# A change to a kernel

A Trainium2 kernel in raw Bass. Each change is traced through the code before it is run; then its result is given, and at the end why.

## The inputs

From the reference program:

~~~python
kernel_name = 'mk_decoder_postln_d1_seqx_r8_eb86b8'
~~~

The reference program's inputs, by name, type and shape:

~~~text
x: float32 [8, 128, 512]
ctx_4096: float32 [8, 128, 512]
mask_1x1xSxS2_ff0: float32 [1, 1, 128, 128]
L0_attn_w_in: float32 [1284, 512]
L0_attn_conv_w: float32 [768, 4]
L0_attn_conv_b: float32 [768]
L0_attn_A_log: float32 [4]
L0_attn_D: float32 [4]
L0_attn_dt_bias: float32 [4]
L0_attn_w_out: float32 [512, 512]
L0_attn_ln1_w: float32 [512]
L0_attn_ln2_w: float32 [512]
L0_attn_gate_w: float32 [1792, 512]
L0_attn_up_w: float32 [1792, 512]
L0_attn_down_w: float32 [512, 1792]
L0_xattn_Wq: float32 [4096, 512]
L0_xattn_Wk: float32 [1024, 512]
L0_xattn_Wv: float32 [1024, 512]
L0_xattn_Wo: float32 [512, 4096]
L0_xattn_q_norm_w: float32 [128]
L0_xattn_k_norm_w: float32 [128]
L0_ffn_router_w: float32 [4, 512]
L0_ffn_A: float32 [4, 16, 512]
L0_ffn_B: float32 [4, 512, 16]
~~~

## The kernel

This version passes the check below. Parts that the changes do not touch are left out, as marked.

~~~python
from contextlib import ExitStack
import concourse.bass as bass
from concourse import mybir
B, L, DM = 8, 128, 512
P = 128
KT = DM // P
HALF = 4
NTOK = HALF * L
NH, DSTATE, DCONV = 4, 128, 4
NCONV = 6
NPIECE = NCONV + NH
INTER = 1792
MLP_IT = INTER // (2 * P)
GROUPS, GH, HD = 8, 4, 128
NE, RANK = 4, 16
EPS = 1e-5
LORA_SCALE = 4.0
ATANH_TERMS = 8
def build_program(nc, x, ctx_t, mask, consts, fold_in, chan, rows, w_dt, w_in, w_out, w_gu, w_dn,
# ... lines 20 to 25 left out
    X = mybir.AxisListType.X
    ctx = ExitStack()
    with ctx:
        def sb(where, name, shape, dt=fp32):
            return where.enter_context(nc.sbuf_tensor(name, shape, dt))
        def sem(name):
            return ctx.enter_context(nc.semaphore(name))
# ... lines 33 to 36 left out
        res = sb(ctx, "res", [P, B, DM])
# ... lines 38 to 46 left out
        xn = sb(ctx, "xn", [P, 2, DM])
        junk = sb(ctx, "junk", [P, DM], bf16)
        stat = sb(ctx, "stat", [P, 32])
        var = sb(ctx, "var", [P, 48])
        rstd = sb(ctx, "rstd", [P, 48])
        lnb = sb(ctx, "lnb", [P, B])
        bst = sb(ctx, "bst", [P, 2, 6])
        mv = sb(ctx, "mv", [P, 48, 2])
        with ExitStack() as m:
            row_sb = sb(m, "row_sb", [P, 2 * DM + 3 * NH])
# ... lines 57 to 62 left out
            dt_sb = sb(m, "dt_sb", [P, B * NH])
# ... lines 64 to 70 left out
            zt = sb(m, "zt", [P, NH, B * L])
# ... lines 72 to 78 left out
        ctx_hi = sb(ctx, "ctx_hi", [P, KT, B * L], f32r)
        ctx_lo = sb(ctx, "ctx_lo", [P, KT, B * L], f32r)
        with ExitStack() as m:
            h_hi = sb(m, "h_hi", [P, 2, B * L], f32r)
            h_lo = sb(m, "h_lo", [P, 2, B * L], f32r)
            sg = sb(m, "sg", [P, 2, NTOK])
            hb = sb(m, "hb", [P, 2, NTOK])
            xre = sb(m, "xre", [P, B, DM])
        with ExitStack() as m:
# ... lines 88 to 99 left out
            qv = sb(m, "qv", [P, 2 * GH, HALF])
            qr = sb(m, "qr", [P, 2 * GH, HALF])
            nmax = sb(m, "nmax", [P, 2, GH])
            psum_ = sb(m, "psum_", [P, 2, GH])
            prec = sb(m, "prec", [P, 2, GH])
            ra_sb = sb(m, "ra_sb", [P, KT, NE + NE * RANK])
# ... lines 106 to 113 stand in the diff
            gsum = sb(m, "gsum", [P, B])
            midt = sb(m, "midt", [NE * RANK, B, P])
            mr = sb(m, "mr", [P, B])
            fold = sb(m, "fold", [P, P])
            qpart = sb(m, "qpart", [P, 2, GH * 16])
            with ExitStack() as early:
                q2 = sb(early, "q2", [P, 2, NTOK])
                q2t = sb(early, "q2t", [P, NTOK])
            x2t = sb(m, "x2t", [P, 2, KT, P])
            mid = sb(m, "mid", [P, B, NE, RANK])
        bank = [ctx.enter_context(nc.psum_tensor(f"bank{i}", [P, 512], fp32)) for i in range(8)]
        ld_x = [sem(f"ld_x{b}") for b in range(B)]
# ... lines 126 to 137 left out
        n_ssq, n_var, n_rstd, n_x = sem("n_ssq"), sem("n_var"), sem("n_rstd"), sem("n_x")
        n_t, n_hi, n_lo, n_bn, n_mv = sem("n_t"), sem("n_hi"), sem("n_lo"), sem("n_bn"), sem("n_mv")
        n_b, vlo_done = sem("n_b"), sem("vlo_done")
# ... lines 141 to 171 left out
        kt_mm, kt_ev = sem("kt_mm"), sem("kt_ev")
        s_mm, s_done, max_done, p_exp, p_rec, p_norm = (sem("s_mm"), sem("s_done"), sem("max_done"),
                                                        sem("p_exp"), sem("p_rec"), sem("p_norm"))
        pt_mm, pthi_done, ptlo_done = sem("pt_mm"), sem("pthi_done"), sem("ptlo_done")
        pv_mm, othi_done, otlo_done = sem("pv_mm"), sem("othi_done"), sem("otlo_done")
        d_mm, d_add = sem("d_mm"), sem("d_add")
# ... lines 178 to 183 stand in the diff
        WKV_COL = 0
        WQ_COL = [1024, 1536, 3072, 3584]
        OUT_BANK = [6, 6, 6, 6, 6, 7, 6, 7]
# ... lines 187 to 192 stand in the diff
            return raw_b[:, (p - 4) * 512:(p - 3) * 512] if 4 <= p < 8 else raw_a[:, p % 8 * 512:(p % 8 + 1) * 512]
        @block.sync
        def _(sp_eng):
            def load_x(b):
                sp_eng.dma_start(res[:, b, :], x[b]).then_inc(ld_x[b], 16)
            def load_win(p):
# ... lines 199 to 203 left out
            sp_eng.dma_start(row_sb[:, 0:DM], rows[0:DM].partition_broadcast(P)).then_inc(ld_small[1], 16)
# ... lines 205 to 210 left out
            sp_eng.dma_start(row_sb[:, DM:], rows[DM:].partition_broadcast(P)).then_inc(ld_small[5], 16)
# ... lines 212 to 246 left out
            sp_eng.wait_ge(n_x, 16)
# ... lines 248 to 264 left out
            sp_eng.wait_ge(n_x, 24)
            sp_eng.dma_start(mask_sb[:, :], mask).then_inc(ld_small[4], 16)
            sp_eng.dma_start(ra_sb[:, :, :], w_ra).then_inc(ld_lora[0], 16)
            sp_eng.dma_start(bl_sb[:, :], w_b).then_inc(ld_lora[1], 16)
# ... lines 269 to 280 left out
            for b in range(B):
                sp_eng.wait_ge(n_x, 33 + b)
                sp_eng.dma_start(out[b], res[:, b, :]).then_inc(st_out, 16)
            sp_eng.wait_ge(st_out, 16 * B)
        @block.tensor
        def _(pe):
            mm = nc.tensor.matmul
# ... lines 288 to 291 left out
            def norm_t(i, banks):
                pe.wait_ge(n_x, i + 1)
# ... lines 294 to 333 left out
            def ssm1(b):
# ... lines 335 to 342 left out
                mm(bank[2][:, :], strict, md[:, b % 2, :, :], start=True, stop=True).then_inc(cum_mm, 1)
                if b >= 2:
                    pe.wait_ge(att_done, b - 1)
                mm(bank[3 + b % 2][:, :], xbc[:, n, 1, tok], xbc[:, n, 2:6, tok], start=True, stop=True).then_inc(sc_mm, 1)
            def ssm2(b):
# ... lines 348 to 351 left out
                mm(bank[5][:, :], xtok[:, b % 2, :], att[:, :, :], start=True, stop=True).then_inc(y_mm, 1)
# ... lines 353 to 459 left out
            def mlp_step(c):
                first, last = (isinstance(c, int) and c == x for x in (0, MLP_IT - 1))
# ... lines 462 to 507 left out
            def qs_step(g, n):
# ... lines 509 to 512 left out
                mm(bank[7][:, 0:GH * 16], fold[:, :], qpart[:, n, :], start=True, stop=True).then_inc(qs_mm, 1)
# ... lines 514 to 519 left out
            def s_step(g, jj):
# ... lines 521 to 524 left out
                if not (isinstance(g, int) and t_i == 0):
                    pe.wait_ge(s_done, t_i)
# ... lines 527 to 531 left out
            def pt_step(g, jj):
                t_i = 8 * g + jj
                pe.wait_ge(p_norm, t_i + 1)
                if not (isinstance(g, int) and t_i == 0):
                    pe.wait_ge(ptlo_done, t_i)
                for h in range(GH):
                    t = nc.tensor.transpose(bank[4][:, h * L:(h + 1) * L], pb[:, jj % 2, h, :], ident)
                t.then_inc(pt_mm, 1)
            def pv_step(g, jj):
                t_i = 8 * g + jj
                pe.wait_ge(ptlo_done, t_i + 1)
                if not (isinstance(g, int) and t_i == 0):
                    pe.wait_ge(otlo_done, t_i)
# ... lines 545 to 547 left out
            def d_step(g, jj):
                t_i = 8 * g + jj
                pe.wait_ge(otlo_done, t_i + 1)
                if not (isinstance(g, int) and t_i == 0):
                    pe.wait_ge(d_add, t_i)
                for h in range(GH):
                    hs = slice(h * L, (h + 1) * L)
                    c0 = WO_COL[h]
                    if jj == 0:
                        pe.wait_ge(wo_l, 4 * g + h + 1)
                    t = mm3(bank[6][:, :], ot_hi[:, hs], ot_lo[:, hs], w_hi[:, c0:c0 + 512],
                            w_lo[:, c0:c0 + 512], h == 0, h == GH - 1)
                t.then_inc(d_mm, 1)
            def slot(g, jj, lead=True, before=True):
# ... lines 562 to 568 left out
                else:
                    kt_step(pg, pn)
                    if lead:
                        q_step(g + 1, n, 0)
                s_step(*((g, jj + 1) if j < 3 else (pg, 4 * pn)))
                pt_step(g, jj)
                if before:
                    d_step(*((g, jj - 1) if jj else (g - 1, 7)))
# ... lines 577 to 588 left out
            mm(bank[7][:, 0:48], fold[:, :], qpart[:, 0, 0:48], start=True, stop=True).then_inc(qsa_mm, 1)
# ... lines 590 to 592 left out
            mm(bank[7][:, 48:64], fold[:, :], qpart[:, 0, 48:64], start=True, stop=True).then_inc(qs_mm, 1)
            s_step(0, 0)
            slot(0, 0, before=False)
            with pe.Fori(0, GROUPS - 1) as g:
                for jj in range(1, 8):
                    slot(g, jj)
                slot(g + 1, 0)
            def lora_in(b):
# ... lines 601 to 609 stand in the diff
                pe.wait_ge(n_x, i + 1)
                if i >= 26:
                    pe.wait_ge(f_x2t, i - 25)
                for k in range(KT):
                    t = nc.tensor.transpose(tb[i % 2][:, k * P:(k + 1) * P], res[:, i - 24, k * P:(k + 1) * P],
                                            ident)
# ... lines 616 to 647 stand in the diff
                slot(last, jj, lead=False)
            pe.wait_ge(kt_ev, 2 * GROUPS)
# ... lines 650 to 670 stand in the diff
            A = nc.scalar.activation
            def square(i):
                if i < 8:
                    act.wait_ge(ld_x[i], 16)
                else:
                    act.wait_ge(o_add, i - 7)
                if i >= 1:
                    act.wait_ge(n_ssq, i)
                A(junk[:, :], res[:, i % 8, :], ACT.Square, accum_out=stat[:, i:i + 1]).then_inc(n_ssq, 1)
            def norm_hi(i, banks):
                act.wait_ge(n_t, i + 1)
                b = i % 8
                A(act_hi[:, :, b * L:(b + 1) * L], banks[i % 2][:, :].rearrange("p (k n) -> p k n", k=KT),
                  ACT.Copy).then_inc(n_hi, 1)
            def win_hi(p):
                act.wait_ge(ld_win[p % 8], 16 * (p // 8 + 1))
                A(w_hi[:, p * 512:(p + 1) * 512], mamba_raw(p), ACT.Copy).then_inc(win_h, 1)
# ... lines 688 to 695 left out
            A(wdt_hi[:, :], wdt_raw[:, :], ACT.Copy).then_inc(dt_w, 1)
# ... lines 697 to 699 left out
            A(a2[:, :], row_sb[:, 2 * DM:2 * DM + NH], ACT.Exp).then_inc(setup_a, 1)
# ... lines 701 to 703 left out
            def in_evac(f):
                n, p = order[f]
                act.wait_ge(in_mm, f + 1)
                if p < NCONV:
# ... lines 708 to 712 left out
                    A(pre[:, q % 2, :, DCONV - 1:], bank[f % 2][:, :].rearrange("p (s n) -> p s n", s=HALF),
                      ACT.Copy)
                    if q >= 3:
                        act.wait_ge(conv_out, q - 2)
                    A(cbuf[:, q % 3, :], bank[f % 2][:, :], ACT.Identity,
                      bias=cw[:, NCONV * DCONV + p:NCONV * DCONV + p + 1],
                      scale=cw[:, p * DCONV + DCONV - 1:p * DCONV + DCONV]).then_inc(conv_ev, 1)
                else:
# ... lines 721 to 723 left out
                    A(th[:, 0, :], bank[f % 2][:, :], ACT.Tanh, scale=0.5).then_inc(z_th, 1)
            def conv_tanh(q):
# ... lines 726 to 728 left out
                A(th[:, 1 + q % 2, :], cbuf[:, q % 3, :], ACT.Tanh).then_inc(conv_th, 1)
            def dt_evac(n):
# ... lines 731 to 733 left out
                A(dt_row[:, :], bank[6][0:NH, :], ACT.Copy).then_inc(dt_ev, 1)
            def dt_exp(n):
                act.wait_ge(dt_a, n + 1)
                A(sp[:, 2, :], sp[:, 1, :], ACT.Exp).then_inc(dt_exp_done, 1)
            def x_evac(b):
# ... lines 739 to 741 left out
                A(xtok[:, b % 2, :], bank[7][:, 0:P], ACT.Copy).then_inc(xt_ev, 1)
# ... lines 743 to 751 left out
            def y_split(b):
# ... lines 753 to 755 left out
                A(y_hi[:, b % 4, :, :], yb[:, b % 2, :, :], ACT.Copy).then_inc(yhi_done, 1)
# ... lines 757 to 812 left out
            def wout_hi(k):
# ... lines 814 to 816 left out
                A(w_hi[:, OUT_COL + k * 512:OUT_COL + (k + 1) * 512], raw_b[:, k * 512:(k + 1) * 512],
                  ACT.Copy).then_inc(wout_h, 1)
# ... lines 819 to 833 left out
            def gu_hi(c, i):
# ... lines 835 to 839 left out
                A(w_hi[:, GU_COL + i * 512:GU_COL + (i + 1) * 512], raw_a[:, i * 512:(i + 1) * 512],
                  ACT.Copy).then_inc(gu_h, 1)
            def dn_hi(c, i):
# ... lines 843 to 845 left out
                A(w_hi[:, DN_COL + i * 512:DN_COL + (i + 1) * 512], raw_b[:, i * 512:(i + 1) * 512],
                  ACT.Copy).then_inc(dn_h, 1)
# ... lines 848 to 867 left out
            def silu(c, m_i):
# ... lines 869 to 871 left out
                A(sg[:, m_i % 2, :], bank[(2, 4)[m_i % 2]][:, :], ACT.Silu).then_inc(silu_done, 1)
            def h_split(c, m_i):
# ... lines 874 to 877 left out
                A(h_hi[:, k, n * NTOK:(n + 1) * NTOK], hb[:, m_i % 2, :], ACT.Copy).then_inc(hhi_done, 1)
            def ctx_split(i):
                act.wait_ge(ld_ctx[i % 2], 16 * (i // 2 + 1))
                if i == 0:
                    act.wait_ge(o_mm, 8)
                    act.wait_ge(n_x, 16)
                A(ctx_hi[:, i // 2, i % 2 * 512:(i % 2 + 1) * 512],
                  raw_b[:, 1024 + i % 2 * 512:1536 + i % 2 * 512], ACT.Copy).then_inc(cx_h, 1)
            def mlp_step(c):
                first, last = (isinstance(c, int) and c == x for x in (0, MLP_IT - 1))
# ... lines 888 to 909 left out
            def wkv_hi(g, i):
# ... lines 911 to 915 left out
                A(w_hi[:, WKV_COL + i * 512:WKV_COL + (i + 1) * 512], raw_b[:, i * 512:(i + 1) * 512],
                  ACT.Copy).then_inc(wkv_h, 1)
            def wq_hi(g, h):
# ... lines 919 to 923 left out
                A(w_hi[:, WQ_COL[h]:WQ_COL[h] + 512], raw_a[:, h * 512:(h + 1) * 512],
                  ACT.Copy).then_inc(wq_h, 1)
# ... lines 926 to 937 left out
            def q_evac(g, n, h):
# ... lines 939 to 942 left out
                A(q2[:, h % 2, :], bank[(5 * n + h) % 2][:, :], ACT.Square).then_inc(qsq_done, 1)
                if not (isinstance(g, int) and 8 * g + 4 * n < 8):
                    act.wait_ge(s_mm, 8 * g + 4 * n - 4)
                A(q_t[:, n, h, :], bank[(5 * n + h) % 2][:, :], ACT.Copy).then_inc(q_ev, 1)
            def kv_evac(g, n, j):
# ... lines 948 to 957 left out
                A(v_hi[:, n, j, :], kv_bank(g, n, j)[:, HD:2 * HD], ACT.Copy).then_inc(vhi_done, 1)
            def kt_evac(g, n):
# ... lines 960 to 965 left out
                A(k_t[:, n, :], bank[(5 * n + 4) % 2][:, :], ACT.Copy, scale=qk_w[:, 0:1]).then_inc(kt_ev, 1)
            def softmax_exp(g, jj):
                t_i = 8 * g + jj
                act.wait_ge(max_done, t_i + 1)
                for h in range(GH):
                    t = A(pb[:, jj % 2, h, :], pb[:, jj % 2, h, :], ACT.Exp, bias=nmax[:, jj % 2, h:h + 1],
                          accum_out=psum_[:, jj % 2, h:h + 1])
                t.then_inc(p_exp, 1)
            def pt_evac(g, jj):
# ... lines 975 to 977 left out
                A(pt_hi[:, :], bank[4][:, :], ACT.Copy).then_inc(pthi_done, 1)
            def ot_evac(g, jj):
# ... lines 980 to 982 left out
                A(ot_hi[:, :], bank[5][:, :], ACT.Copy).then_inc(othi_done, 1)
            def slot(g, jj, lead=True, refill=True):
# ... lines 985 to 991 left out
                else:
                    kt_evac(pg, pn)
                    if lead:
# ... lines 995 to 1007 left out
            def ln_apply(i):
                act.wait_ge(n_b, i - 15)
                A(res[:, i - 16, :], res[:, i - 16, :], ACT.Identity, bias=lnb[:, i - 16:i - 15],
                  scale=rstd[:, i:i + 1]).then_inc(n_x, 1)
# ... lines 1012 to 1029 left out
            with act.Fori(0, GROUPS - 1) as g:
# ... lines 1031 to 1033 left out
            def x2_evac(b):
                act.wait_ge(n_t, 25 + b)
                if b >= 2:
                    act.wait_ge(ra_mm, b - 1)
                A(x2t[:, b % 2, :, :], tb[b % 2][:, :].rearrange("p (k n) -> p k n", k=KT), ACT.Copy)\
                    .then_inc(f_x2t, 1)
            def last_norm(b):
                act.wait_ge(n_rstd, 33 + b)
                act.wait_ge(mr_done, b + 1)
                A(res[:, b, :], res[:, b, :], ACT.Identity, bias=mr[:, b:b + 1], scale=rstd[:, 32 + b:33 + b])\
# ... lines 1044 to 1077 stand in the diff
            TT = nc.gpsimd.tensor_tensor
            def lo(dst, src, hi, done):
                TT(dst, src, f32(hi), ALU.subtract).then_inc(done, 1)
            def rsqrt(i):
                pool.wait_ge(n_var, i + 1)
                TT(rstd[:, i:i + 1], var[:, i:i + 1], pow_m[:, 0:1], ALU.pow).then_inc(n_rstd, 1)
            def win_rest(p):
                pool.wait_ge(win_h, p + 1)
                s = slice(p * 512, (p + 1) * 512)
# ... lines 1087 to 1089 left out
            for i in range(4):
                rsqrt(i)
# ... lines 1092 to 1096 left out
            TT(diag_d[:, :, :], d2[:, :].unsqueeze(2).to_broadcast([P, NH, L]),
               ident.unsqueeze(1).to_broadcast([P, NH, L]), ALU.mult).then_inc(diag_done, 1)
            TT(qk_w[:, :], chan_sb[:, nq:nq + 1], chan_sb[:, nq + 1:nq + 2], ALU.mult).then_inc(setup_p, 1)
            for p in range(2, 6):
                win_rest(p)
            def decay_in(b):
# ... lines 1103 to 1108 left out
                TT(md[:, b % 2, :, :], dt_sb[:, b * NH:(b + 1) * NH].unsqueeze(2).to_broadcast([P, NH, L]),
                   tri_half.unsqueeze(1).to_broadcast([P, NH, L]), ALU.mult).then_inc(md_done, 1)
            def decay_out(b):
                pool.wait_ge(exp_done, b + 1)
                TT(em[:, b % 2, :, :], em[:, b % 2, :, :], md[:, b % 2, :, :], ALU.mult).then_inc(em_done, 1)
# ... lines 1114 to 1116 left out
            for i in range(4, 8):
                rsqrt(i)
# ... lines 1119 to 1121 left out
            def wout_rest(k):
                pool.wait_ge(wout_h, k + 1)
                s = slice(OUT_COL + k * 512, OUT_COL + (k + 1) * 512)
# ... lines 1125 to 1141 left out
            def gu_rest(c, i):
                pool.wait_ge(gu_h, 4 * c + i + 1)
                s = slice(GU_COL + i * 512, GU_COL + (i + 1) * 512)
# ... lines 1145 to 1168 left out
            def add_x(b):
                pool.wait_ge(ld_xre[b // HALF], 16)
                pool.wait_ge(n_x, 9 + b)
                TT(res[:, b, :], res[:, b, :], xre[:, b, :], ALU.add).then_inc(x_add, 1)
            def mlp_step(c):
                first, last = (isinstance(c, int) and c == x for x in (0, MLP_IT - 1))
# ... lines 1175 to 1197 left out
            def wq_rest(g, h):
                pool.wait_ge(wq_h, 4 * g + h + 1)
                s = slice(WQ_COL[h], WQ_COL[h] + 512)
                lo(w_lo[:, s], raw_a[:, h * 512:(h + 1) * 512], w_hi[:, s], wq_l)
            def wo_rest(g, h):
                pool.wait_ge(wo_h, 4 * g + h + 1)
                s = slice(WO_COL[h], WO_COL[h] + 512)
# ... lines 1205 to 1209 left out
            def q_rsqrt(g, n):
                u = 2 * g + n
                pool.wait_ge(qv_done, u + 1)
                if not (isinstance(g, int) and u < 2):
                    pool.wait_ge(s_done, 4 * u - 4)
                TT(qr[:, 4 * n:4 * n + 4, :].rearrange("p h j -> p (h j)"),
                   qv[:, 4 * n:4 * n + 4, :].rearrange("p h j -> p (h j)"), pow_m[:, 0:4 * HALF], ALU.pow)\
                    .then_inc(qr_done, 1)
            def q_rsqrt_part(ready, h0, h1, done):
                pool.wait_ge(ready, 1)
                TT(qr[:, h0:h1, :].rearrange("p h j -> p (h j)"), qv[:, h0:h1, :].rearrange("p h j -> p (h j)"),
                   pow_m[:, 0:(h1 - h0) * HALF], ALU.pow).then_inc(done, 1)
            def k_rsqrt(g, n):
# ... lines 1223 to 1225 left out
                TT(kv[:, 2, :], kv[:, 1, :], pow_m[:, 0:HALF], ALU.pow).then_inc(kr_done, 1)
            def p_scale(g, jj):
                pool.wait_ge(p_rec, 8 * g + jj + 1)
                TT(pb[:, jj % 2, :, :], pb[:, jj % 2, :, :],
                   prec[:, jj % 2, :].unsqueeze(2).to_broadcast([P, GH, L]), ALU.mult).then_inc(p_norm, 1)
# ... lines 1231 to 1247 left out
            for i in range(16, 24):
                rsqrt(i)
# ... lines 1250 to 1260 left out
            with pool.Fori(0, GROUPS - 1) as g:
                for jj in range(1, 8):
                    slot(g, jj)
                slot(g + 1, 0, refill=False)
            last = GROUPS - 1
            for jj in range(1, 4):
                slot(last, jj, refill=False)
                rsqrt(23 + jj)
# ... lines 1269 to 1276 stand in the diff
            V = nc.vector
            TT, STT, TS = V.tensor_tensor, V.scalar_tensor_tensor, V.tensor_scalar
            count = [0]
            def link(ins):
                count[0] += 1
                ins.then_inc(vch, 1)
                dve.wait_ge(vch, count[0])
            def lo(dst, src, hi, done):
                TT(dst, src, f32(hi), ALU.subtract).then_inc(done, 1)
            def rms_var(i):
                dve.wait_ge(n_ssq, i + 1)
                TS(var[:, i:i + 1], stat[:, i:i + 1], 1.0 / DM, EPS, ALU.mult, ALU.add).then_inc(n_var, 1)
            def rms_x(i):
# ... lines 1290 to 1294 left out
                STT(xn[:, i % 2, :], res[:, i % 8, :], rstd[:, i:i + 1],
                    row_sb[:, i // 8 * DM:(i // 8 + 1) * DM], ALU.mult, ALU.mult).then_inc(n_x, 1)
# ... lines 1297 to 1302 left out
            V.memset(pre[:, :, :, :], 0.0).then_inc(setup_v, 1)
            V.memset(pow_m[:, :], -0.5).then_inc(setup_v, 1)
# ... lines 1305 to 1316 left out
            TT(wdt_lo[:, :], wdt_raw[:, :], f32(wdt_hi[:, :]), ALU.subtract).then_inc(dt_w, 1)
            dve.wait_ge(ld_small[2], 16)
            dve.wait_ge(ld_small[5], 16)
            TS(cw[:, :], chan_sb[:, 0:NCONV * DCONV + NCONV], 0.5, None, ALU.mult)
            TS(d2[:, :], row_sb[:, 2 * DM + NH:2 * DM + 2 * NH], 0.5, None, ALU.mult).then_inc(setup_v, 1)
            norm_lo(3, nb)
            dve.wait_ge(setup_a, 1)
            TS(a2[:, :], a2[:, :], -2.0, None, ALU.mult)
            V.tensor_copy(sp[:, 6, 0:NH], row_sb[:, 2 * DM + 2 * NH:2 * DM + 3 * NH]).then_inc(setup_v, 1)
            def conv(q, beside=None):
# ... lines 1327 to 1329 left out
                for k in (2, 1, 0):
                    t = STT(c, pre[:, q % 2, :, k:k + L], cw[:, p * DCONV + k:p * DCONV + k + 1], c,
                            ALU.mult, ALU.add)
                    if k == 0:
                        t.then_inc(conv_c, 1)
                    elif k == 1 and beside:
# ... lines 1336 to 1340 left out
                    else:
                        link(t)
            def conv_silu(q):
                dve.wait_ge(conv_th, q + 1)
                STT(xbc[:, q // NCONV, q % NCONV, :], th[:, 1 + q % 2, :], 1.0, cbuf[:, q % 3, :],
                    ALU.add, ALU.mult).then_inc(conv_out, 1)
# ... lines 1347 to 1352 left out
            def dt_in(n):
                dve.wait_ge(dt_t, n + 1)
                bias = sp[:, 6, 0:NH].unsqueeze(1).to_broadcast([P, HALF, NH])
# ... lines 1356 to 1360 left out
                V.tensor_copy(sp[:, 1, :], sp[:, 3, :]).then_inc(dt_a, 1)
# ... lines 1362 to 1373 left out
            def att_mul(b):
# ... lines 1375 to 1382 left out
                TT(att[:, :, :], att[:, :, :], diag_d[:, :, :], ALU.add).then_inc(att_done, 1)
            def y_out(b):
# ... lines 1385 to 1388 left out
                TT(yb[:, b % 2, :, :], zt[:, :, b * L:(b + 1) * L],
                   bank[5][:, :].rearrange("p (h n) -> p h n", h=NH), ALU.mult).then_inc(y1_done, 1)
            def add_res(i, b, o):
                dve.wait_ge(o_mm, i + 1)
                TT(res[:, b, :], res[:, b, :], bank[o][:, :], ALU.add).then_inc(o_add, 1)
# ... lines 1394 to 1478 left out
            norm_lo(11, tb)
            rms_x(13)
            add_res(7, 7, OUT_BANK[7])
            rms_var(15)
            norm_lo(12, tb)
            rms_x(14)
            def ln_stats(i):
                b = i % 8
                if i >= 18:
                    dve.wait_ge(n_mv, i - 17)
                V.bn_stats(bst[:, i % 2, :], res[:, b, :]).then_inc(n_bn, 1)
                dve.wait_ge(n_bn, i - 15)
                V.bn_aggr(mv[:, i, :], bst[:, i % 2, :]).then_inc(n_mv, 1)
                dve.wait_ge(n_mv, i - 15)
# ... lines 1493 to 1499 stand in the diff
                cs = slice(i % 2 * 512, (i % 2 + 1) * 512)
                lo(ctx_lo[:, i // 2, cs], raw_b[:, 1024 + i % 2 * 512:1536 + i % 2 * 512],
                   ctx_hi[:, i // 2, cs], cx_l)
            def v_rest(g, n, j):
                i = 8 * g + 4 * n + j
# ... lines 1505 to 1508 left out
                V.tensor_copy(kraw[:, j, :], kv_bank(g, n, j)[:, 0:HD]).then_inc(kraw_done, 1)
            def mlp_step(c):
                first, last = (isinstance(c, int) and c == x for x in (0, MLP_IT - 1))
                for m_i in range(4):
# ... lines 1513 to 1516 left out
                    TT(hb[:, m_i % 2, :], sg[:, m_i % 2, :], bank[(3, 5)[m_i % 2]][:, :], ALU.mult)\
# ... lines 1518 to 1527 left out
                for b in range(B):
# ... lines 1529 to 1534 left out
                    if last:
                        dve.wait_ge(o_add, 9 + 8 * c + b)
                        ln_stats(16 + b)
                        if b >= 1:
                            ln_bias(15 + b)
# ... lines 1540 to 1547 left out
            def k_var(g, n):
# ... lines 1549 to 1551 left out
                TS(kv[:, 1, :], kv[:, 0, :], 1.0 / HD, EPS, ALU.mult, ALU.add).then_inc(kvar_done, 1)
            def k_norm(g, n):
                dve.wait_ge(kr_done, 2 * g + n + 1)
                dve.wait_ge(kraw_done, 8 * g + 4 * n + 4)
                TT(kraw[:, :, :], kraw[:, :, :], kv[:, 2, :].unsqueeze(2).to_broadcast([P, HALF, HD]), ALU.mult)\
                    .then_inc(kn_done, 1)
            def q_part(g, n, h):
# ... lines 1559 to 1562 left out
                V.transpose(q2t[:, :], q2[:, h % 2, :]).then_inc(qtr_done, 1)
                dve.wait_ge(qtr_done, i + 1)
                V.tensor_reduce(qpart[:, n, h * 16:(h + 1) * 16], q2t[:, :].rearrange("p (t d) -> p t d", d=32),
                                X, ALU.add).then_inc(qp_done, 1)
            def q_var(g, n):
# ... lines 1568 to 1571 left out
                for tb in range(4):
                    rows_ = slice(32 * tb, 32 * tb + 32)
                    t = TS(qv[rows_, 4 * n:4 * n + 4, :].rearrange("p h j -> p (h j)"),
                           bank[7][rows_, 0:GH * 16].rearrange("p (c t) -> p c t", t=4)[:, :, tb],
                           HD * EPS, None, ALU.add)
                t.then_inc(qv_done, 1)
            def q_var_part(ready, h0, h1, done):
                dve.wait_ge(ready, 1)
                for tb in range(4):
                    rows_ = slice(32 * tb, 32 * tb + 32)
                    t = TS(qv[rows_, h0:h1, :].rearrange("p h j -> p (h j)"),
                           bank[7][rows_, h0 * 16:h1 * 16].rearrange("p (c t) -> p c t", t=4)[:, :, tb],
                           HD * EPS, None, ALU.add)
                t.then_inc(done, 1)
            def softmax_max(g, jj):
# ... lines 1587 to 1592 left out
                for h in range(GH):
                    t = STT(pb[:, jj % 2, h, :], bank[3][:, h * L:(h + 1) * L], qr[:, 4 * n + h, j:j + 1],
                            mask_sb[:, :], ALU.mult, ALU.add)
                t.then_inc(s_done, 1)
                dve.wait_ge(s_done, t_i + 1)
                V.tensor_reduce(nmax[:, jj % 2, :], pb[:, jj % 2, :, :], X, ALU.max, negate=True)\
                    .then_inc(max_done, 1)
            def softmax_rec(g, jj):
                dve.wait_ge(p_exp, 8 * g + jj + 1)
                V.reciprocal(prec[:, jj % 2, :], psum_[:, jj % 2, :]).then_inc(p_rec, 1)
# ... lines 1603 to 1605 left out
            def ot_rest(g, jj):
                dve.wait_ge(othi_done, 8 * g + jj + 1)
                lo(ot_lo[:, :], bank[5][:, :], ot_hi[:, :], otlo_done)
            def add_out(g, jj):
                t_i = 8 * g + jj
                dve.wait_ge(d_mm, t_i + 1)
                TT(res[:, jj, :], res[:, jj, :], bank[6][:, :], ALU.add).then_inc(d_add, 1)
            def slot(g, jj, lead=True, before=True):
# ... lines 1614 to 1630 left out
                else:
                    pt_rest(g, jj)
                    softmax_max(*turn)
                    if lead:
                        q_part(g + 1, n, 0)
                if before:
                    add_out(*((g, jj - 1) if jj else (g - 1, 7)))
# ... lines 1638 to 1644 stand in the diff
            norm_lo(21, (bank[4], bank[5]))
            q_part(0, 0, 0)
            k_norm(0, 0)
            norm_lo(22, (bank[4], bank[5]))
            q_part(0, 0, 1)
            norm_lo(23, (bank[4], bank[5]))
# ... lines 1651 to 1654 left out
            dve.wait_ge(n_x, 24)
# ... lines 1656 to 1659 left out
            with dve.Fori(0, GROUPS - 1) as g:
                for jj in range(1, 8):
                    slot(g, jj)
                slot(g + 1, 0)
            def ln2(i):
                b = i % 8
                dve.wait_ge(n_rstd, i + 1)
# ... lines 1667 to 1710 stand in the diff
            link(t)
            for e in range(NE):
                if e:
                    t = V.memset(cmp_m[:, 0, e, 0:e], 1.0)
                if e < NE - 1:
                    t = V.memset(cmp_m[:, 1, e, e + 1:NE], 1.0)
# ... lines 1717 to 1740 stand in the diff
                dve.wait_ge(d_add, 8 * last + b + 1)
# ... lines 1742 to 1765 stand in the diff
            last_mean(7)
_OUT = ((B, L, DM), "float32")
def kernel(x, ctx_4096, mask_1x1xSxS2_ff0, L0_attn_w_in, L0_attn_conv_w, L0_attn_conv_b, L0_attn_A_log,
           L0_attn_D, L0_attn_dt_bias, L0_attn_w_out, L0_attn_ln1_w, L0_attn_ln2_w, L0_attn_gate_w,
           L0_attn_up_w, L0_attn_down_w, L0_xattn_Wq, L0_xattn_Wk, L0_xattn_Wv, L0_xattn_Wo,
           L0_xattn_q_norm_w, L0_xattn_k_norm_w, L0_ffn_router_w, L0_ffn_A, L0_ffn_B):
# ... lines 1772 to 1783 left out
    w_q = pieces(L0_xattn_Wq, P).reshape(GROUPS, GH, P, 512).transpose(0, 2, 1, 3).reshape(GROUPS, P, 2048)
    wk, wv = (a(w).reshape(GROUPS, HD, KT, P).transpose(0, 3, 2, 1) for w in (L0_xattn_Wk, L0_xattn_Wv))
    w_o = a(L0_xattn_Wo).T.reshape(GROUPS, GH, HD, DM).transpose(0, 2, 1, 3).reshape(GROUPS, P, 2048)
# ... lines 1787 to 1789 left out
    arrays = {
        "x": a(x),
        "ctx_t": a(ctx_4096).reshape(B * L, KT, P).transpose(1, 2, 0),
# ... lines 1793 to 1802 left out
        "w_out": a(L0_attn_w_out).T.reshape(NH, P, DM).transpose(1, 0, 2).reshape(P, NH * DM),
        "w_gu": w_gu.transpose(0, 3, 1, 2, 4).reshape(MLP_IT, P, 2048),
        "w_dn": a(L0_attn_down_w).T.reshape(MLP_IT, 2, P, DM).transpose(0, 2, 1, 3).reshape(MLP_IT, P, 1024),
        "w_q": w_q,
        "w_kv": np.concatenate([wk, wv], 3).reshape(GROUPS, P, 1024),
        "w_o": w_o,
        "w_ra": np.concatenate([a(L0_ffn_router_w), a(L0_ffn_A).reshape(NE * RANK, DM)], 0)
                  .reshape(NE + NE * RANK, KT, P).transpose(2, 1, 0),
        "w_b": a(L0_ffn_B).transpose(0, 2, 1).reshape(NE * RANK, DM),
# ... lines 1812 to 1820 left out
~~~

## The check

Each version is built for the chip and then run in the instruction-level simulator with its race detector on. The run must end, and the outputs must be finite and agree with the reference within bounds. A version can fail by a data race, a semaphore race, a deadlock, NaN or inf, wrong values, a read of memory that it has not written, or a refusal by the build. The simulator fills memory that was never written with NaN and refuses most reads of bytes that still belong to an earlier tile.

## Change 1, to the kernel above

~~~diff
--- before.py
+++ after.py
@@ -106,8 +106,9 @@
             bl_sb = sb(m, "bl_sb", [NE * RANK, DM])
             cmp_m = sb(m, "cmp_m", [P, 2, NE, NE])
             lg = sb(m, "lg", [P, B, NE])
-            c1 = sb(m, "c1", [P, B, NE, NE])
-            c2 = sb(m, "c2", [P, B, NE, NE])
+            dif = sb(m, "dif", [P, B, NE, NE])
+            beat = sb(m, "beat", [P, B, NE, 2, NE])
+            asum = sb(m, "asum", [P, 2, 3])
             rank_t = sb(m, "rank_t", [P, B, NE])
             lmax = sb(m, "lmax", [P, B])
             ge = sb(m, "ge", [P, B, NE])
@@ -178,6 +179,8 @@
         f_x2t, ra_mm, lg_done, f_exp, mid_done = (sem("f_x2t"), sem("ra_mm"), sem("lg_done"),
                                                   sem("f_exp"), sem("mid_done"))
         mt_mm, mt_ev, dl_mm, dl_add, mr_done = sem("mt_mm"), sem("mt_ev"), sem("dl_mm"), sem("dl_add"), sem("mr_done")
+        dl_cp, dl_pool, a_sum, a_mean, a_ssq = (sem("dl_cp"), sem("dl_pool"), sem("a_sum"), sem("a_mean"),
+                                                sem("a_ssq"))
         block = ctx.enter_context(nc.Block())
         OUT_COL = 0
         DN_COL, GU_COL = 2048, 3072
@@ -187,6 +190,18 @@
         WQ_SLOT = {1: (0, 1), 3: (2,), 4: (3,)}
         WO_COL = [2048, 2560, 4096, 4608]
         RAC = NE + NE * RANK
+        GATES = [(0, 4), (4, 7), (7, 8)]
+        RA_BANK = [2, 7, 3]
+        DL_BANK = [4, 5, 6, 4, 5, 6, 4, 5]
+        BY_ACT = (0, 2)
+        def gates_of(b):
+            return 0 if b < 4 else 1 if b < 7 else 2
+        def ra_bank(i):
+            return bank[RA_BANK[i]][:, 0:(GATES[i][1] - GATES[i][0]) * RAC].rearrange("p (b c) -> p b c", c=RAC)
+        def dl_freed(b):
+            if b in BY_ACT:
+                return dl_cp, BY_ACT.index(b) + 1
+            return dl_add, sum(x not in BY_ACT for x in range(b + 1))
         def kv_bank(g, n, j):
             return bank[2 + j % 2] if isinstance(g, int) and g == n == 0 else bank[2]
         def mamba_raw(p):
@@ -601,9 +616,12 @@
                 if b == 0:
                     pe.wait_ge(ld_lora[0], 16)
                 pe.wait_ge(f_x2t, b + 1)
-                o = bank[(2, 7)[b // 4]]
+                if b == 7:
+                    pe.wait_ge(s_done, 8 * GROUPS)
+                i = gates_of(b)
+                o, c = bank[RA_BANK[i]], b - GATES[i][0]
                 for k in range(KT):
-                    t = mm(o[:, b % 4 * RAC:(b % 4 + 1) * RAC], x2t[:, b % 2, k, :], ra_sb[:, k, :],
+                    t = mm(o[:, c * RAC:(c + 1) * RAC], x2t[:, b % 2, k, :], ra_sb[:, k, :],
                            start=(k == 0), stop=(k == KT - 1))
                 t.then_inc(ra_mm, 1)
             def f_norm_t(i):
@@ -616,32 +634,30 @@
                 t.then_inc(n_t, 1)
             def mt_step(i):
                 pe.wait_ge(mid_done, i + 1)
-                for b in range(4 * i, 4 * i + 4):
-                    t = nc.tensor.transpose(bank[(2, 7)[i]][0:NE * RANK, b % 4 * P:(b % 4 + 1) * P],
+                b0, b1 = GATES[i]
+                for b in range(b0, b1):
+                    t = nc.tensor.transpose(bank[RA_BANK[i]][0:NE * RANK, (b - b0) * P:(b - b0 + 1) * P],
                                             mid[:, b, :, :].rearrange("p e r -> p (e r)"), ident)
                 t.then_inc(mt_mm, 1)
             def dl_step(b):
+                pe.wait_ge(mt_ev, gates_of(b) + 1)
                 if b == 0:
                     pe.wait_ge(ld_lora[1], 16)
-                    pe.wait_ge(s_done, 8 * GROUPS)
                     pe.wait_ge(ptlo_done, 8 * GROUPS)
-                pe.wait_ge(mt_ev, b // 4 + 1)
-                if b >= 2:
-                    pe.wait_ge(dl_add, b - 1)
-                mm(bank[3 + b % 2][:, :], midt[:, b, :], bl_sb[:, :], start=True, stop=True)\
-                    .then_inc(dl_mm, 1)
+                elif b == 1:
+                    pe.wait_ge(otlo_done, 8 * GROUPS)
+                elif b == 2:
+                    pe.wait_ge(d_add, 8 * GROUPS)
+                else:
+                    pe.wait_ge(*dl_freed(b - 3))
+                mm(bank[DL_BANK[b]][:, :], midt[:, b, :], bl_sb[:, :], start=True, stop=True).then_inc(dl_mm, 1)
             def last_slot(jj, fill):
-                if jj == 4:
-                    d_step(last, 3)
                 if jj < 7:
                     s_step(last, jj + 1)
-                pt_step(last, jj)
                 for step, b in fill:
                     step(b)
-                if jj > 4:
-                    d_step(last, jj - 1)
-                if jj == 7:
-                    mt_step(0)
+                pt_step(last, jj)
+                d_step(last, jj - 1)
                 pv_step(last, jj)
             last = GROUPS - 1
             for jj in range(1, 4):
@@ -650,21 +666,26 @@
             pe.wait_ge(q_ev, 8 * GROUPS)
             pe.wait_ge(qv_done, 2 * GROUPS)
             last_slot(4, ((f_norm_t, 24), (f_norm_t, 25)))
-            last_slot(5, ((lora_in, 0), (f_norm_t, 26), (lora_in, 1), (f_norm_t, 27)))
-            last_slot(6, ((lora_in, 2), (lora_in, 3), (f_norm_t, 28)))
-            last_slot(7, ((lora_in, 4), (f_norm_t, 29)))
-            dl_step(0)
+            last_slot(5, ((lora_in, 0), (lora_in, 1), (f_norm_t, 26)))
+            last_slot(6, ((lora_in, 2), (f_norm_t, 27)))
+            last_slot(7, ((lora_in, 3), (f_norm_t, 28)))
+            lora_in(4)
+            f_norm_t(29)
+            d_step(last, 7)
+            mt_step(0)
+            f_norm_t(30)
             lora_in(5)
-            d_step(last, 7)
-            dl_step(1)
-            f_norm_t(30)
             lora_in(6)
             f_norm_t(31)
+            dl_step(0)
             lora_in(7)
+            dl_step(1)
             dl_step(2)
             dl_step(3)
             mt_step(1)
-            for b in range(4, 8):
+            dl_step(4)
+            mt_step(2)
+            for b in range(5, 8):
                 dl_step(b)
         @block.scalar
         def _(act):
@@ -1044,34 +1065,65 @@
                     .then_inc(n_x, 1)
             def gate_exp(i):
                 act.wait_ge(lg_done, i + 1)
-                A(ge[:, 4 * i:4 * i + 4, :], ge[:, 4 * i:4 * i + 4, :], ACT.Exp).then_inc(f_exp, 1)
+                tl = slice(*GATES[i])
+                A(ge[:, tl, :], ge[:, tl, :], ACT.Exp).then_inc(f_exp, 1)
             def mt_evac(i):
                 act.wait_ge(mt_mm, i + 1)
-                A(midt[:, 4 * i:4 * i + 4, :], bank[(2, 7)[i]][0:NE * RANK, :].rearrange("p (b n) -> p b n", b=4),
+                b0, b1 = GATES[i]
+                A(midt[:, b0:b1, :], bank[RA_BANK[i]][0:NE * RANK, 0:(b1 - b0) * P].rearrange("p (b n) -> p b n", n=P),
                   ACT.Copy).then_inc(mt_ev, 1)
+            def ln2_apply(i):
+                act.wait_ge(n_b, 9 + i - 27)
+                A(res[:, i - 24, :], res[:, i - 24, :], ACT.Identity, bias=lnb[:, i - 24:i - 23],
+                  scale=rstd[:, i:i + 1]).then_inc(n_x, 1)
+            def dl_copy(k):
+                act.wait_ge(dl_mm, BY_ACT[k] + 1)
+                A(xn[:, k, :], bank[DL_BANK[BY_ACT[k]]][:, :], ACT.Copy).then_inc(dl_cp, 1)
+            def dl_stats(k):
+                b = BY_ACT[k]
+                act.wait_ge(dl_pool, k + 1)
+                if k:
+                    act.wait_ge(a_ssq, k)
+                A(junk[:, :], res[:, b, :], ACT.Identity, accum_out=asum[:, k, 0:1]).then_inc(a_sum, 1)
+                act.wait_ge(a_sum, k + 1)
+                A(asum[:, k, 1:2], asum[:, k, 0:1], ACT.Copy, scale=-1.0 / DM).then_inc(a_mean, 1)
+                act.wait_ge(a_mean, k + 1)
+                A(junk[:, :], res[:, b, :], ACT.Square, bias=asum[:, k, 1:2], accum_out=asum[:, k, 2:3])\
+                    .then_inc(a_ssq, 1)
             last = GROUPS - 1
             for jj in range(1, 4):
                 slot(last, jj, lead=False, refill=False)
-            def last_slot(jj, tiles):
+            def last_slot(jj, apply, tiles):
+                if apply is not None:
+                    ln2_apply(apply)
+                for b in tiles:
+                    x2_evac(b)
                 pt_evac(last, jj)
                 if jj < 7:
                     softmax_exp(last, jj + 1)
-                for b in tiles:
-                    x2_evac(b)
-                if jj == 7:
-                    mt_evac(0)
+                else:
+                    gate_exp(0)
+                    ln2_apply(29)
                 ot_evac(last, jj)
-            last_slot(4, (0, 1))
-            last_slot(5, (2, 3))
-            last_slot(6, (4,))
-            gate_exp(0)
-            last_slot(7, (5,))
+            last_slot(4, None, (0, 1))
+            last_slot(5, None, (2,))
+            last_slot(6, 27, (3,))
+            last_slot(7, 28, (4,))
+            x2_evac(5)
+            ln2_apply(30)
+            mt_evac(0)
             x2_evac(6)
+            ln2_apply(31)
             x2_evac(7)
             gate_exp(1)
-            last_norm(0)
+            dl_copy(0)
+            dl_stats(0)
+            gate_exp(2)
+            dl_copy(1)
             mt_evac(1)
-            for b in range(1, B):
+            mt_evac(2)
+            dl_stats(1)
+            for b in range(B):
                 last_norm(b)
         @block.gpsimd
         def _(pool):
@@ -1269,8 +1321,18 @@
             for jj in range(4, 8):
                 if jj < 7:
                     p_scale(last, jj + 1)
-                rsqrt(23 + jj)
-            for i in range(31, 40):
+                if jj > 4:
+                    rsqrt(22 + jj)
+            def dl_sum(k):
+                pool.wait_ge(dl_cp, k + 1)
+                b = BY_ACT[k]
+                TT(res[:, b, :], res[:, b, :], xn[:, k, :], ALU.add).then_inc(dl_pool, 1)
+            rsqrt(30)
+            rsqrt(31)
+            dl_sum(0)
+            rsqrt(32)
+            dl_sum(1)
+            for i in range(33, 40):
                 rsqrt(i)
         @block.vector
         def _(dve):
@@ -1493,7 +1555,7 @@
                 TS(var[:, i:i + 1], mv[:, i, 1:2], EPS, None, ALU.add).then_inc(n_var, 1)
             def ln_bias(i):
                 dve.wait_ge(n_rstd, i + 1)
-                STT(lnb[:, i - 16:i - 15], mv[:, i, 0:1], -1.0, rstd[:, i:i + 1], ALU.mult, ALU.mult)\
+                STT(lnb[:, i % 8:i % 8 + 1], mv[:, i, 0:1], -1.0, rstd[:, i:i + 1], ALU.mult, ALU.mult)\
                     .then_inc(n_b, 1)
             def ctx_rest(i):
                 dve.wait_ge(cx_h, i + 1)
@@ -1638,7 +1700,8 @@
                 softmax_rec(*turn)
                 if j == 2:
                     q_var(pg, pn)
-                ot_rest(g, jj)
+                if lead or jj < 3:
+                    ot_rest(g, jj)
             norm_lo(20, (bank[4], bank[5]))
             ln_bias(23)
             k_var(0, 0)
@@ -1667,44 +1730,49 @@
                 TS(res[:, b, :], res[:, b, :], mv[:, i, 0:1], rstd[:, i:i + 1], ALU.subtract, ALU.mult).then_inc(n_x, 1)
             def last_mean(b):
                 dve.wait_ge(n_rstd, 33 + b)
+                if b in BY_ACT:
+                    TT(mr[:, b:b + 1], asum[:, BY_ACT.index(b), 1:2], rstd[:, 32 + b:33 + b], ALU.mult)\
+                        .then_inc(mr_done, 1)
+                    return
                 STT(mr[:, b:b + 1], mv[:, 32 + b, 0:1], -1.0, rstd[:, 32 + b:33 + b], ALU.mult, ALU.mult)\
                     .then_inc(mr_done, 1)
             def gates_rank(i):
-                tl = slice(4 * i, 4 * i + 4)
-                ps = bank[(2, 7)[i]][:, 0:4 * RAC].rearrange("p (b c) -> p b c", b=4)
-                dve.wait_ge(ra_mm, 4 * i + 4)
-                link(V.tensor_copy(lg[:, tl, :], ps[:, :, 0:NE]))
-                own = lg[:, tl, :].unsqueeze(3).to_broadcast([P, 4, NE, NE])
-                other = lg[:, tl, :].unsqueeze(2).to_broadcast([P, 4, NE, NE])
-                TT(c1[:, tl, :, :], other, own, ALU.is_ge)
-                link(TT(c2[:, tl, :, :], other, own, ALU.is_gt))
-                TT(c1[:, tl, :, :], c1[:, tl, :, :], cmp_m[:, 0, :, :].unsqueeze(1).to_broadcast([P, 4, NE, NE]),
-                   ALU.mult)
-                link(TT(c2[:, tl, :, :], c2[:, tl, :, :],
-                        cmp_m[:, 1, :, :].unsqueeze(1).to_broadcast([P, 4, NE, NE]), ALU.mult))
-                link(TT(c1[:, tl, :, :].rearrange("p b e f -> p (b e f)"), c1[:, tl, :, :].rearrange("p b e f -> p (b e f)"),
-                        c2[:, tl, :, :].rearrange("p b e f -> p (b e f)"), ALU.add))
+                b0, b1 = GATES[i]
+                tl, nb_ = slice(b0, b1), b1 - b0
+                dve.wait_ge(ra_mm, b1)
+                link(V.tensor_copy(lg[:, tl, :], ra_bank(i)[:, :, 0:NE]))
+                own = lg[:, tl, :].unsqueeze(3).to_broadcast([P, nb_, NE, NE])
+                other = lg[:, tl, :].unsqueeze(2).to_broadcast([P, nb_, NE, NE])
+                TT(dif[:, tl, :, :], other, own, ALU.subtract)
+                link(V.tensor_reduce(lmax[:, tl], lg[:, tl, :], X, ALU.max))
+                for x, op in ((0, ALU.is_ge), (1, ALU.is_gt)):
+                    t = STT(beat[:, tl, :, x, :], dif[:, tl, :, :], 0.0,
+                            cmp_m[:, x, :, :].unsqueeze(1).to_broadcast([P, nb_, NE, NE]), op, ALU.mult)
+                link(t)
                 V.tensor_reduce(rank_t[:, tl, :].rearrange("p b e -> p (b e)"),
-                                c1[:, tl, :, :].rearrange("p b e f -> p (b e) f"), X, ALU.add)
-                link(V.tensor_reduce(lmax[:, tl], lg[:, tl, :], X, ALU.max))
-                TT(ge[:, tl, :], lg[:, tl, :], lmax[:, tl].unsqueeze(2).to_broadcast([P, 4, NE]), ALU.subtract)\
+                                beat[:, tl, :, :, :].rearrange("p b e t f -> p (b e) (t f)"), X, ALU.add)
+                TT(ge[:, tl, :], lg[:, tl, :], lmax[:, tl].unsqueeze(2).to_broadcast([P, nb_, NE]), ALU.subtract)\
                     .then_inc(lg_done, 1)
             def gates_mid(i):
-                tl = slice(4 * i, 4 * i + 4)
-                ps = bank[(2, 7)[i]][:, 0:4 * RAC].rearrange("p (b c) -> p b c", b=4)
+                b0, b1 = GATES[i]
+                tl, nb_ = slice(b0, b1), b1 - b0
                 dve.wait_ge(f_exp, i + 1)
                 fl = ge[:, tl, :].rearrange("p b e -> p (b e)")
                 link(STT(fl, rank_t[:, tl, :].rearrange("p b e -> p (b e)"), 1.5, fl, ALU.is_lt, ALU.mult))
                 link(V.tensor_reduce(gsum[:, tl], ge[:, tl, :], X, ALU.add))
                 link(V.reciprocal(gsum[:, tl], gsum[:, tl]))
-                link(TS(gsum[:, tl], gsum[:, tl], LORA_SCALE, None, ALU.mult))
-                link(TT(ge[:, tl, :], ge[:, tl, :], gsum[:, tl].unsqueeze(2).to_broadcast([P, 4, NE]), ALU.mult))
-                TT(mid[:, tl, :, :], ps[:, :, NE:].rearrange("p b (e r) -> p b e r", e=NE),
-                   ge[:, tl, :].unsqueeze(3).to_broadcast([P, 4, NE, RANK]), ALU.mult).then_inc(mid_done, 1)
+                link(STT(ge[:, tl, :], ge[:, tl, :], LORA_SCALE,
+                         gsum[:, tl].unsqueeze(2).to_broadcast([P, nb_, NE]), ALU.mult, ALU.mult))
+                TT(mid[:, tl, :, :], ra_bank(i)[:, :, NE:].rearrange("p b (e r) -> p b e r", e=NE),
+                   ge[:, tl, :].unsqueeze(3).to_broadcast([P, nb_, NE, RANK]), ALU.mult).then_inc(mid_done, 1)
             def add_delta(b):
                 dve.wait_ge(dl_mm, b + 1)
-                TT(res[:, b, :], res[:, b, :], bank[3 + b % 2][:, :], ALU.add).then_inc(dl_add, 1)
-                dve.wait_ge(dl_add, b + 1)
+                TT(res[:, b, :], res[:, b, :], bank[DL_BANK[b]][:, :], ALU.add).then_inc(dl_add, 1)
+                dve.wait_ge(dl_add, dl_freed(b)[1])
+            def act_var(k):
+                dve.wait_ge(a_ssq, k + 1)
+                i = 32 + BY_ACT[k]
+                TS(var[:, i:i + 1], asum[:, k, 2:3], 1.0 / DM, EPS, ALU.mult, ALU.add).then_inc(n_var, 1)
             for e in range(NE):
                 V.memset(cmp_m[:, 0, e, :], 0.0)
                 t = V.memset(cmp_m[:, 1, e, :], 0.0)
@@ -1717,24 +1785,26 @@
             link(t)
             last = GROUPS - 1
             def last_slot(jj):
-                b = jj - 1
+                ot_rest(last, jj - 1)
                 if jj == 4:
-                    add_out(last, b)
+                    ln2(26)
                 if jj < 7:
                     softmax_max(last, jj + 1)
                 else:
-                    gates_mid(0)
+                    ln_stats(29)
+                    gates_rank(0)
                 pt_rest(last, jj)
+                if jj > 4 and jj < 7:
+                    ln_stats(22 + jj)
                 if jj < 7:
                     softmax_rec(last, jj + 1)
-                if jj > 4:
-                    add_out(last, b)
-                dve.wait_ge(d_add, 8 * last + b + 1)
-                ln_stats(24 + b)
-                ot_rest(last, jj)
-                ln2(24 + b)
-                if jj == 6:
-                    gates_rank(0)
+                else:
+                    gates_mid(0)
+                    ln_bias(29)
+                    ot_rest(last, 7)
+                add_out(last, jj - 1)
+                if jj > 4 and jj < 7:
+                    ln_bias(22 + jj)
             for jj in range(1, 4):
                 slot(last, jj, lead=False)
                 b = jj - 1
@@ -1742,24 +1812,29 @@
                 ln_stats(24 + b)
                 if b:
                     ln2(23 + b)
-            ln2(26)
             for jj in range(4, 8):
                 last_slot(jj)
-            add_delta(0)
+            dve.wait_ge(d_add, 8 * last + 7)
+            ln_stats(30)
+            ln_bias(30)
             add_out(last, 7)
             dve.wait_ge(d_add, 8 * GROUPS)
             ln_stats(31)
-            ln_stats(32)
-            ln2(31)
+            ln_bias(31)
+            gates_rank(1)
+            gates_mid(1)
+            gates_rank(2)
+            act_var(0)
+            gates_mid(2)
             add_delta(1)
             ln_stats(33)
             last_mean(0)
-            gates_rank(1)
-            add_delta(2)
-            ln_stats(34)
+            act_var(1)
+            add_delta(3)
             last_mean(1)
-            gates_mid(1)
-            for b in range(3, B):
+            ln_stats(35)
+            last_mean(2)
+            for b in range(4, B):
                 add_delta(b)
                 ln_stats(32 + b)
                 last_mean(b - 1)
~~~

### Trace

1. The diff in order.
- Buffers: `c1`/`c2` become `dif`, `beat`, `asum`.
- New semaphores `dl_cp`, `dl_pool`, `a_sum`, `a_mean`, `a_ssq`.
- New tables: `GATES` (0-4, 4-7, 7-8), `RA_BANK` 2/7/3, `DL_BANK` 4/5/6 rotating, `BY_ACT = (0, 2)`.
- PE: `lora_in`, `mt_step`, `dl_step`, `last_slot` and the tail are reordered.
- ACT: `ln2_apply`, `dl_copy`, `dl_stats` are new; the gate functions follow `GATES`.
- Pool: `rsqrt` moves, `dl_sum` is new.
- DVE: the `lnb` index becomes `i % 8`, `ot_rest` is conditional, the gates are rewritten, `act_var` is new, and the tail calls `ln_stats` for 27 to 31, 33 and 35 to 39.

2. Banks of the gate logits. Gate 0 uses bank 2 with 4·68 = 272 columns, gate 1 uses bank 7 with 204, gate 2 uses bank 3 with 68. Bank 3 held the scores; `lora_in(7)` waits `s_done` 64, after every score read. The transposes in `mt_step(i)` overwrite the same bank after `mid_done` i+1, the last reader of the logits. This place is ordered.

3. Banks of the deltas. `dl_step(0)` writes bank 4 after `ptlo_done` 64. `dl_step(1)` writes bank 5 after `otlo_done` 64, and `dl_step(2)` bank 6 after `d_add` 64. From b = 3 the wait is `dl_freed(b - 3)`: b=3 waits `dl_cp` 1, b=4 waits `dl_add` 1, b=5 waits `dl_cp` 2, b=6 waits `dl_add` 2, b=7 waits `dl_add` 3. The increments of `dl_add` come from `add_delta` 1, 3, 4, ..., so value 2 is tile 3 and value 3 is tile 4. Each bank is freed by its own reader.

4. `n_x` has two incrementing engines. DVE raises 25 to 27 through `ln2(24..26)`; ACT raises 28 to 32 through `ln2_apply(27..31)`. Can ACT overtake DVE? `ln2_apply(27)` waits `n_b` 9, which `ln_bias(27)` raises at the end of slot 5, after `ln2(26)` in slot 4 of the same DVE queue, with the `softmax_max` waits between them. The targets for 28 to 31 are 10 to 13, and the calls come in that order. The `lnb` column is `27 % 8` = 3 on write and `i - 24` = 3 on read. The counts hold.

5. Could the new slots of the last group block each other? Slot 5 of PE needs `n_x` 27 from `ln2(26)`, which needs `n_rstd` 27, raised by Pool at jj=3. ACT slot 6 needs `n_b` 9; DVE slot 5 reaches `ln_bias(27)` with Pool's `rsqrt(27)` issued at jj=5. `gates_rank(0)` waits `ra_mm` 4, from `lora_in(3)` in PE slot 7, which needs `x2_evac(3)` in ACT slot 6 and `f_norm_t(27)` in PE slot 6. `gates_mid(0)` waits `f_exp` 1, issued by ACT before `ln2_apply(29)`. No cycle shows.

6. `ln_stats(27)`, `(28)` and `(29)` lose the old `dve.wait_ge(d_add, ...)`. Is `res` complete? For 27 and 28, `add_out` is followed by `softmax_max`, whose wait on its own `s_done` covers the earlier DVE work. For 29, `add_out(last, 5)` ends slot 6, followed only by `ln_bias(28)` and `ot_rest(last, 6)`; slot 7 has no `softmax_max`. `ot_rest` waits `othi_done` 63, whose PE chain passed `d_step(5)`, and that needs only `d_add` 61. No printed wait covers `d_add` 62 before `V.bn_stats` reads `res[:, 5, :]`. The Trainium skill's VectorE page says DRAIN does not make a same-engine read-after-write safe, but also that one intervening DVE op removes the staleness; two stand here. This remains a possible race, dependent on how the detector counts such pairs.

7. The counts inside `ln_stats`, which the diff leaves as printed: `V.bn_stats(...).then_inc(n_bn, 1)`, then `dve.wait_ge(n_bn, i - 15)`, then `bn_aggr` with `n_mv` and `dve.wait_ge(n_mv, i - 15)`. The first call is i=16 and waits for 1. Calls 16 to 23 come from the MLP, 24 to 26 from the loop over jj 1 to 3, 27 and 28 from slots 5 and 6, 29 from slot 7, and 30 and 31 from the tail. After call 31, `n_bn` = `n_mv` = 16, equal to 31 - 15. Up to here every wait for `i - 15` is met exactly.

8. The next call. The old tail ran `ln_stats(32)` and then 33. The new tail takes tile 0 to ACT: `dl_stats(0)` raises `a_sum`, `a_mean`, `a_ssq`, and `act_var(0)` raises `n_var`; neither raises `n_bn` or `n_mv`. So `ln_stats(33)` follows `add_delta(1)` with `n_bn` at 16. Its opening wait is `n_mv` >= 33 - 17 = 16, met. `bn_stats` raises `n_bn` to 17. Then comes `dve.wait_ge(n_bn, 18)`. Could another instruction raise it to 18? The only printed incrementer is `bn_stats` in this function, and the following one stands behind this wait on the same queue. The old code reached 18 because call 32 supplied the 17th increment, so its counts show no spare increment. DVE stops there on every schedule.

9. What follows. `last_mean(0)` never runs, so `mr_done` stays 0. ACT reaches `last_norm(0)` at the latest and stops on `mr_done` 1; SP stops on `n_x` 33 and the output stores are not issued. Tile 2 would create a second gap at `ln_stats(35)`, two short.

10. Remaining places. `act_var` supplies `n_var` 33, which `rsqrt(32)` needs, after the Pool `dl_sum(0)`. `dl_stats(1)` writes `junk` after `a_ssq` 1. `xn` slots 0 and 1 were last used by norms long finished. `beat` sums 8 terms per expert in four dimensions or fewer after `rearrange`. `dif > 0` replaces `other > own`, which is the same comparison in value. `asum` is written by ACT before each read, with a wait.

11. Weighing. The `n_bn` wait for 18 with 17 increments possible is certain on every schedule; the pair in step 6 is earlier but only possible. The forecast is a run that stops in `ln_stats(33)`.

Verdict before the run: it deadlocks (chance of passing: 3 in 100).

### Result

The version failed with a data race.

~~~text
RaceCondition: Single-core race (core 0)
READ(res) without proper synchronization with prior op WRITE(res) which is DVE instruction #1273, but this READ is only synchronized with DVE instructions through #1272.
Prior Instruction I-5363 : DVE TensorTensor wait:S[d_mm]>=62 out=[dt.float32@res_set+2560:[[4096, 128], [1, 512]]] in=[dt.float32@res_set+2560:[[4096, 128], [1, 512]], dt.float32@bank6_set:[[512, 128], [1, 512]]] op=AluOpType.add  update:S[d_add]++1
Current Instruction I-5369 : DVE BNStats wait:S[n_mv]>=12 out=[dt.float32@bst_set+6:[[12, 128], [1, 6]]] in=[dt.float32@res_set+2560:[[4096, 128], [1, 512]]]  update:S[n_bn]++1
~~~

## Trying a fix

Step 6 found this race: DVE instruction #1273 is `add_out(last, 5)`, raising `d_add` to 62, and I-5369 is the `V.bn_stats` of `ln_stats(29)`, covered through #1272. A wait for 62 must precede it. The count gap of steps 8 and 9 is mended too.

~~~diff
--- before.py
+++ after.py
@@ -1547,10 +1547,11 @@
             def ln_stats(i):
                 b = i % 8
+                calls = i - 15 - sum(32 + x < i for x in BY_ACT)
                 if i >= 18:
-                    dve.wait_ge(n_mv, i - 17)
+                    dve.wait_ge(n_mv, calls - 1)
                 V.bn_stats(bst[:, i % 2, :], res[:, b, :]).then_inc(n_bn, 1)
-                dve.wait_ge(n_bn, i - 15)
+                dve.wait_ge(n_bn, calls)
                 V.bn_aggr(mv[:, i, :], bst[:, i % 2, :]).then_inc(n_mv, 1)
-                dve.wait_ge(n_mv, i - 15)
+                dve.wait_ge(n_mv, calls)
                 TS(var[:, i:i + 1], mv[:, i, 1:2], EPS, None, ALU.add).then_inc(n_var, 1)
             def ln_bias(i):
@@ -1792,4 +1793,5 @@
                     softmax_max(last, jj + 1)
                 else:
+                    dve.wait_ge(d_add, 8 * last + 6)
                     ln_stats(29)
                     gates_rank(0)
~~~

The wait for `d_add` 62 follows its own increment on the DVE queue, so it orders the read and cannot block. `calls` gives 17 for `ln_stats(33)`, 18 for 35 and 22 for 39, exactly the increments made; earlier calls keep their counts. Waiting for `calls - 1` also protects the reused `bst` half when index 32 or 34 is skipped. The main risk is a further fault in the tail, never yet run, or in a left-out line. Chance of passing: 84 in 100.

The patched version passed the check.

The run confirms both edits together, and neither was tested alone; the patched version was not run on a chip. The patch cures the missing order and gives `ln_stats` counts that match its calls, with no part of the change given up. The forecast says that "earlier calls keep their counts". That holds for the two later waits of each call, but the opening wait goes from `i - 17` to `i - 16` in those calls; the closing `n_mv` wait of the preceding call already meets it, and already protects the reused `bst` half. Tiles 3 and 4 needed no added wait.

## Why change 1 failed

The message shows what was missing: a same-engine Vector read needs a wait or an explicit drain that covers the write. Before the change, `dve.wait_ge(d_add, 8 * last + b + 1)` in `last_slot` supplied it ahead of each `ln_stats(24 + b)`.

For the second fault, a count derived from an index holds only while every index makes its increment; a skipped call whose increment nothing else supplies must be subtracted.

On a chip, the Trainium skill's VectorE page measures one intervening DVE op as removing this staleness, and two stand here. For this pair, likely only the checker objects; not run.

The trace in hindsight. Step 6 named the exact pair and wrote "No printed wait covers `d_add` 62", then called it "a possible race, dependent on how the detector counts such pairs". It let the chip measurement about an intervening op weaken a finding about the detector. The removed `d_add` wait and the `link` helper, which waits for the increment that it attaches to its instruction, both showed that this code orders same-engine dependencies by semaphore.

Step 11 then ranked certainty wrongly: it noted that the pair is earlier, but called it only possible and forecast the later hang.

The second fault, steps 7 to 9, stands by arithmetic, but no run showed it: the race stopped the first run, and the patched version no longer has the gap.

To carry over. When a change removes a wait between a Vector write and a later Vector read of the same bytes, find the wait that still covers that write; intervening ops do not satisfy the race detector, and an earlier missing edge is reported before a later hang.
